# A change to a kernel

A Trainium2 kernel in raw Bass for eight cores. Each change is traced through the code before it is run; then its result is given, and at the end why.

## The inputs

From the reference program:

~~~python
kernel_name = 'mk_seq_postln_d1_jaxref_2048_37e4fd'
def setup_inputs(seed: int = 0):
    np.random.seed(seed)
    _w = jnp.asarray
    def _L0_attn_setup():
        import jax, jax.numpy as jnp
        import numpy as np
        D_MODEL = 2048
        HEADS = 16
        HEAD_DIM = D_MODEL // HEADS
        key = jax.random.key(seed)
        k1, k2, k3 = jax.random.split(key, 3)
        B, S = (1, 2048)
        x = jax.random.normal(k1, (B, S, D_MODEL), dtype=jnp.float32)
        Wqkv_w = jax.random.normal(k2, (D_MODEL + 2 * HEAD_DIM, D_MODEL), dtype=jnp.float32) * D_MODEL ** (-0.5)
        Wqkv_b = jnp.zeros((D_MODEL + 2 * HEAD_DIM,), dtype=jnp.float32)
        out_w = jax.random.normal(k3, (D_MODEL, D_MODEL), dtype=jnp.float32) * D_MODEL ** (-0.5)
        out_b = jnp.zeros((D_MODEL,), dtype=jnp.float32)
        return {'x': x, 'Wqkv_w': Wqkv_w, 'Wqkv_b': Wqkv_b, 'out_w': out_w, 'out_b': out_b}
    _L0_attn_in = _L0_attn_setup()
    def _L0_ffn_setup():
        import jax, jax.numpy as jnp
        import numpy as np
        N_HEAD = 16
        N_EMBD = 2048
        R = 8
        HEAD_DIM = N_EMBD // N_HEAD
        D_STD = HEAD_DIM - R
        THRESHOLD = 0.1
        B, T = (4, 1024)
        key = jax.random.key(seed)
        k1, k2, k3, k4, k5 = jax.random.split(key, 5)
        fused_dim = 2 * N_HEAD * D_STD + N_EMBD + 2 * N_HEAD * R
        x = jax.random.normal(k1, (B, T, N_EMBD), dtype=jnp.float32)
        Wa = jax.random.normal(k2, (N_EMBD, fused_dim), dtype=jnp.float32) * 0.02
        Wp = jax.random.normal(k3, (N_EMBD, N_EMBD), dtype=jnp.float32) * 0.02
        w_std = jax.random.uniform(k4, (N_HEAD,), dtype=jnp.float32, minval=0.3, maxval=0.7)
        w_rec = jax.random.uniform(k5, (N_HEAD,), dtype=jnp.float32)
        return {'x': x, 'Wa': Wa, 'Wp': Wp, 'w_std': w_std, 'w_rec': w_rec}
    _L0_ffn_in = _L0_ffn_setup()
    _d = {
        "L0_attn_x": _L0_attn_in["x"],
        "L0_attn_Wqkv_w": _L0_attn_in["Wqkv_w"],
        "L0_attn_Wqkv_b": _L0_attn_in["Wqkv_b"],
        "L0_attn_out_w": _L0_attn_in["out_w"],
        "L0_attn_out_b": _L0_attn_in["out_b"],
        "L0_ffn_Wa": _L0_ffn_in["Wa"],
        "L0_ffn_Wp": _L0_ffn_in["Wp"],
        "L0_ffn_w_std": _L0_ffn_in["w_std"],
        "L0_ffn_w_rec": _L0_ffn_in["w_rec"],
    }
    _x0 = _d["L0_attn_x"]
    _d["L0_attn_x"] = jax.random.normal(jax.random.fold_in(jax.random.key(seed), 1), (8, 2048, 2048), dtype=_x0.dtype)
    del _x0
    return _d
~~~

## The kernel

This version passes the check below. Parts that the changes do not touch are left out, as marked.

~~~python
import math
import contextlib
from collections import namedtuple
import numpy as np
import concourse.bass as bass
import concourse.mybir as mybir
from concourse.bass_utils import run_bass_kernel_spmd
F32 = mybir.dt.float32
BF16 = mybir.dt.bfloat16
AF = mybir.ActivationFunctionType
ALU = mybir.AluOpType
AX = mybir.AxisListType
S = 2048
D = 2048
H = 16
NCH = D // 128
NJ = S // 128
NW = S // 512
ISQ = 1.0 / math.sqrt(128.0)
EPS = 1e-5
SCRATCH = 8192
CONST0 = SCRATCH + 544
A0 = CONST0 + 2496
SLOT = 16384
R0 = A0 + 9 * SLOT
N_PT = 5
N_CF = 6
N_RB = 4
N_REC = 4
class Once:
    def __init__(self, engine):
        self.engine = engine
        self.top = {}
    def wait_ge(self, semaphore, count):
        if self.top.get(semaphore.name, 0) < count:
            self.engine.wait_ge(semaphore, count)
            self.top[semaphore.name] = count
Step = namedtuple("Step", "a n k first last pieces diag")
Block = namedtuple("Block", "a n w size steps sb i head")
def full_pieces(c):
    return [(c, 0, 0, 512), (c + 1, 0, 512, 512)]
STEPS = []
BLOCKS = []
for _u in range(32):
    for _i in range(2):
        _w, _T = _u // 8, 2 * (_u // 8) + _i
        _n = len(BLOCKS)
        _g = len(STEPS)
        for _k in range(_T + 1):
            _d = _k == _T
            _pc = [(2 * _k, 0, 0, 512), (2 * _k + 1, 256, 512, 256)] if _d else full_pieces(2 * _k)
            STEPS.append(Step(0, _n, _k, _k == 0, _d, _pc, _d))
        BLOCKS.append(Block(0, _n, _w, _T, range(_g, len(STEPS)), _u, _i, 2 * (_u % 8)))
NG1 = len(STEPS)
for _h in range(H):
    for _w in range(NW):
        _n = len(BLOCKS)
        _g = len(STEPS)
        for _k in range(2 * _w):
            STEPS.append(Step(1, _n, _k, _k == 0, False, full_pieces(2 * _k), False))
        STEPS.append(Step(1, _n, 2 * _w, _w == 0, False, [(4 * _w, 0, 0, 512), (4 * _w + 1, 128, 512, 384)], True))
        STEPS.append(Step(1, _n, 2 * _w + 1, False, True, [(4 * _w + 2, 256, 0, 256), (4 * _w + 3, 384, 256, 128)], True))
        BLOCKS.append(Block(1, _n, _w, _w, range(_g, len(STEPS)), None, None, _h))
NG = len(STEPS)
NB = len(BLOCKS)
NB1 = 64
def head_first(h):
    return BLOCKS[NB1 + 4 * h].steps[0]
def head_last(h):
    return BLOCKS[NB1 + 4 * h + 3].steps[-1]
def sb_last(u):
    return BLOCKS[2 * u + 1].steps[-1]
def wide_sums(n):
    return BLOCKS[n].size >= (2 if BLOCKS[n].a == 0 else 1)
def sums_of(g):
    s = STEPS[g]
    size = BLOCKS[s.n].size
    if s.a == 0:
        if size == 0:
            return 3
        if size == 1:
            return 1 if s.k == 0 else 3
    if s.a == 1 and size == 0:
        return 2 if s.k == 0 else 3
    if s.k == 0:
        return 0
    if not s.diag:
        return 1
    return 3 if s.last else 2
SUMS = [sums_of(g) for g in range(NG)]
SUM_TOP = []
for _g in range(NG):
    SUM_TOP.append(SUMS[_g] + (SUM_TOP[-1] if _g else 0))
PT_SUMMED = [SUM_TOP[g] if SUMS[g] else SUM_TOP[g] + 1 for g in range(NG)]
MASKED = [g for g in range(NG) if STEPS[g].diag]
MASK_NO = {g: i + 1 for i, g in enumerate(MASKED)}
SHIFTS = [("sb", u) for u in range(32)]
BLOCK_SHIFT = [n // 2 for n in range(NB1)]
for _h in range(H):
    if _h in (0, H - 1):
        SHIFTS.append(("early", _h))
        SHIFTS.append(("late", _h))
        BLOCK_SHIFT += [len(SHIFTS) - 2] * 3 + [len(SHIFTS) - 1]
    else:
        SHIFTS.append(("head", _h))
        BLOCK_SHIFT += [len(SHIFTS) - 1] * 4
SHIFT_NO = {s: i for i, s in enumerate(SHIFTS)}
SHIFT_END = [max(BLOCKS[n].steps[-1] for n in range(NB) if BLOCK_SHIFT[n] == i) for i in range(len(SHIFTS))]
UNIT = 0.2157
GROUPS = []
GROUP_NO = {}
TICKS = []
class Tick:
    def __init__(self):
        self.tags = []
        self.todo = []
        self.start = 0.0
    def cost(self):
        t = 0.0
        for tag in self.tags:
            if tag[0] == "unit":
                t += UNIT
            elif tag[0] in ("scores", "values"):
                t += sum(max(UNIT * p[3] / 512, 0.128) for p in STEPS[tag[1]].pieces)
            else:
                t += 0.25
        return t
def units(group):
    gi = len(GROUPS)
    GROUPS.append(group)
    GROUP_NO[group] = gi
    return [("unit", gi, c) for c in range(NCH)]
def lone_ticks(groups):
    for group in groups:
        t = Tick()
        t.tags = units(group)
        TICKS.append(t)
def step_ticks(steps, groups, n_fill=None, begin=0):
    stream = [u for group in groups for u in units(group)]
    n_fill = n_fill or len(steps)
    done = 0
    for k, g in enumerate(steps):
        t = Tick()
        upto = len(stream) * min(max(k + 1 - begin, 0), n_fill - begin) // (n_fill - begin)
        t.tags = stream[done:upto]
        done = upto
        if g + 2 < NG and STEPS[g + 2].a == STEPS[g].a:
            t.tags.append(("scores", g + 2))
        t.tags.append(("values", g))
        TICKS.append(t)
def queries_of(p, w):
    return [("Q", 2 * p, w), ("Q", 2 * p + 1, w)]
def tiles_of(w):
    return [("O1", 4 * w + n // 4, n % 4) for n in range(16)]
def first_fill(u):
    w, p = divmod(u, 8)
    if w == 0:
        if p < 6:
            return queries_of(p, 1) + queries_of(p + 2, 0)
        return [("K", 0, 1), ("V", 0, 1)] if p == 6 else queries_of(6, 1)
    tiles = tiles_of(w - 1)
    if w == 1:
        share = [0, 3, 3, 3, 3, 4, 0, 0]
        out = {0: queries_of(7, 1), 6: [("K", 0, 2), ("V", 0, 2)]}.get(p, [])
        later = queries_of(0, 2) + queries_of(2, 2) if p == 6 else queries_of(1, 2) + queries_of(3, 2)
        return out + tiles[sum(share[:p]):sum(share[:p + 1])] + (later if p >= 6 else [])
    if w == 2:
        share = [0, 3, 3, 3, 3, 4, 0, 0]
        first = {0: queries_of(4, 2), 1: queries_of(5, 2), 2: queries_of(6, 2), 3: queries_of(7, 2),
                 6: [("K", 0, 3), ("V", 0, 3)] + queries_of(0, 3),
                 7: queries_of(1, 3) + queries_of(2, 3)}.get(p, [])
        return first + tiles[sum(share[:p]):sum(share[:p + 1])]
    share = [0, 1, 2, 2, 2, 2, 4, 3]
    first = queries_of(p + 3, 3) if p < 5 else []
    return first + tiles[sum(share[:p]):sum(share[:p + 1])]
def weight_major(h):
    return [(kind, h, w) for kind in "qkv" for w in range(NW)]
def window(h, w):
    return [(kind, h, w) for kind in "qkv"]
lone_ticks([("K", 0, 0), ("V", 0, 0)] + [("Q", h, 0) for h in range(4)])
TICKS[4].tags.insert(8, ("stat", 0))
TICKS[5].tags.insert(0, ("spread", 0))
TICKS[5].tags += [("scores", 0), ("scores", 1)]
for _u in range(32):
    _at = len(TICKS)
    step_ticks(range(BLOCKS[2 * _u].steps[0], sb_last(_u) + 1), first_fill(_u))
    if _u + 1 < 32:
        TICKS[_at + (1 if _u >= 8 else 0)].tags.insert(0, ("stat", _u + 1))
        TICKS[_at + (4 if _u >= 8 else 1)].tags.insert(0, ("spread", _u + 1))
MID0 = len(TICKS)
lone_ticks([("k", 0, 0), ("q", 0, 0), ("k", 0, 1), ("q", 0, 1)] + [("O1", 12 + j, 0) for j in range(4)]
           + [("v", 0, 0), ("v", 0, 1)] + [("O1", 12 + j, ew) for j in range(4) for ew in range(1, 4)]
           + window(0, 2))
TICKS[-1].tags.insert(8, ("stat", SHIFT_NO[("early", 0)]))
TICKS[-1].tags += [("spread", SHIFT_NO[("early", 0)]), ("scores", NG1), ("scores", NG1 + 1)]
HEAD_TICK = []
for _h in range(H):
    HEAD_TICK.append(len(TICKS))
    _steps = range(head_first(_h), head_last(_h) + 1)
    if _h == 0:
        _wm = weight_major(1)
        step_ticks(_steps, _wm[0:3] + window(0, 3) + _wm[3:])
    elif _h < H - 2:
        step_ticks(_steps, weight_major(_h + 1))
    elif _h == H - 2:
        step_ticks(_steps, window(H - 1, 0) + window(H - 1, 1) + window(H - 1, 2), 17)
    else:
        step_ticks(_steps[:8], window(H - 1, 3))
        step_ticks(_steps[8:], [("O2", n // 4, n % 4) for n in range(8)], None, 2)
lone_ticks([("O2", n // 4, n % 4) for n in range(8, 64)])
for _ in range(6):
    TICKS.append(Tick())
GROUP_TICK = {}
for _i, _t in enumerate(TICKS):
    for _tag in _t.tags:
        if _tag[0] == "unit" and _tag[2] == NCH - 1:
            GROUP_TICK[GROUPS[_tag[1]]] = _i
STEP_TICK = {_tag[1]: _i for _i, _t in enumerate(TICKS) for _tag in _t.tags if _tag[0] == "values"}
for _s, _key in enumerate(SHIFTS):
    if _key[0] == "late":
        _i = GROUP_TICK[("k", _key[1], 3)]
    elif _key[0] == "head":
        _i = GROUP_TICK[("k", _key[1], 3)]
    elif _key == ("early", H - 1):
        _i = GROUP_TICK[("k", H - 1, 2)]
    else:
        continue
    TICKS[_i + 1].tags.insert(0, ("stat", _s))
    TICKS[_i + 2].tags.insert(0, ("spread", _s))
def clock():
    t = 0.0
    for tick in TICKS:
        tick.start = t
        t += max(tick.cost(), 0.95 if any(x[0] == "values" for x in tick.tags) else 0.0)
        if not tick.tags:
            t += 3.0
def at_time(us):
    for i, tick in enumerate(TICKS):
        if tick.start >= us:
            return i
    return len(TICKS) - 1
clock()
SUM_TICK = {}
for _n in range(NB):
    _i = at_time(TICKS[STEP_TICK[BLOCKS[_n].steps[-1]] + 1].start + 2.6)
    while sum(tag[0] in ("stat", "spread", "rowsum") for tag in TICKS[_i].tags) > 1:
        _i += 1
    _at = 0
    if any(tag[0] in ("stat", "spread", "rowsum") for tag in TICKS[_i].tags):
        _at = max([m + 1 for m, tag in enumerate(TICKS[_i].tags) if tag[0] == "unit"] + [1])
        _at = max([_at] + [m + 1 for m, tag in enumerate(TICKS[_i].tags) if tag[0] == "rowsum"])
    TICKS[_i].tags.insert(_at, ("rowsum", _n))
    SUM_TICK[_n] = _i
clock()
def do(i, what):
    TICKS[i].todo.append(what)
def start(i):
    return TICKS[i].start
CF_BUF = [n % (N_CF + 4) if n < 16 else (n - 16) % N_CF for n in range(NB)]
CF_PREV = [max([m for m in range(n) if CF_BUF[m] == CF_BUF[n]], default=None) for n in range(NB)]
NORM_TICK = {}
for _n in range(NB):
    _i = SUM_TICK[_n]
    do(_i, ("rr", _n))
    _late = _n < 56 and _n % 16 < 13
    do(max(_i + 1, at_time(start(_i) + (8.0 if _late else 6.0 if _n < 56 else 3.5))), ("rb", _n))
    _at = at_time(start(_i) + (26.0 if _late else 16.0 if _n < 56 else 11.0))
    NORM_TICK[_n] = max(_at, NORM_TICK[_n - 1] if _n else 0)
    do(NORM_TICK[_n], ("norm", _n))
for _n in range(NB):
    if CF_PREV[_n] is not None:
        assert NORM_TICK[CF_PREV[_n]] <= STEP_TICK[BLOCKS[_n].steps[-1]], _n
def load_of(group):
    kind, h, w = group
    if kind in ("K", "V", "Q"):
        return (kind, h, 0 if kind == "Q" and w == 1 else w)
    return (kind, h)
LOADS = []
LOAD_END = {}
for _g in GROUPS:
    if _g[0] not in ("O1", "O2"):
        if load_of(_g) not in LOADS:
            LOADS.append(load_of(_g))
        LOAD_END[load_of(_g)] = _g
NW1 = sum(1 for _l in LOADS if len(_l) == 3)
ROOM_END = {}
ENTRY = {}
LOAD_COUNT = {}
LOAD_ROOM = {}
N_LOADED = [0] * 6
BO_TICK = None
for _n, _l in enumerate(LOADS):
    _may = [0, 1, 2, 3]
    if _n < NW1 and GROUP_TICK[LOAD_END[_l]] <= STEP_TICK[sb_last(6)]:
        _may += [4, 5]
    elif _n >= NW1 + 4:
        _may += [5]
    _free = {e: -1 if e not in ROOM_END else GROUP_TICK[ROOM_END[e]] for e in _may}
    if _n >= NW1 and 5 in _may and ROOM_END[5][0] in ("K", "V", "Q"):
        _free[5] = MID0 + 11
    _e = min(_may, key=lambda e: (_free[e], e))
    ENTRY[_l] = _e
    LOAD_ROOM[_l] = ROOM_END.get(_e)
    ROOM_END[_e] = LOAD_END[_l]
    N_LOADED[_e] += 1
    LOAD_COUNT[_l] = N_LOADED[_e]
    if _n >= 6:
        if _e == 5 and _n >= NW1 and LOAD_ROOM[_l][0] in ("K", "V", "Q"):
            FIRST_OF_5 = _l
            do(MID0 + 8, ("weights", _l))
        else:
            do(max(_free[_e], 0), ("weights", _l))
BO_ROOM = [max((LOAD_END[_l] for _l in LOADS[:NW1] if ENTRY[_l] == e), key=lambda g: GROUP_TICK[g]) for e in (4, 5)]
do(max(GROUP_TICK[g] for g in BO_ROOM) + 1, ("bo",))
Z_BUF = {}
for _j in range(NJ):
    Z_BUF[(0, _j)] = {12: 2, 13: 3, 14: 0, 15: 1}.get(_j, _j % 2)
    Z_BUF[(1, _j)] = 4 + _j % 4
Z_USE = {}
for _k in Z_BUF:
    Z_USE[_k] = 1 + sum(1 for m in Z_USE if Z_BUF[m] == Z_BUF[_k])
PREV_TILE = {}
for _k in Z_USE:
    PREV_TILE[_k] = next((m for m in Z_USE if Z_BUF[m] == Z_BUF[_k] and Z_USE[m] == Z_USE[_k] - 1), None)
TILE_NO = {(a, j): a * NJ + j for a in (0, 1) for j in range(NJ)}
for _a in (0, 1):
    for _j in range(NJ):
        _o = "O1" if _a == 0 else "O2"
        _i = max(GROUP_TICK[(_o, _j, ew)] for ew in range(4)) + 1
        _i += 1 if _i + 4 < len(TICKS) else 0
        do(_i, ("ln", _a, _j))
        _i += 1
        do(_i, ("rstd", _a, _j))
        do(_i, ("apply", _a, _j))
        do(_i, ("store", _a, _j))
        if _a == 0:
            do(_i, ("cast", _j))
        _first = min(GROUP_TICK[(_o, _j, ew)] for ew in range(4))
        _prev = [m for m in Z_USE if Z_BUF[m] == Z_BUF[(_a, _j)] and Z_USE[m] == Z_USE[(_a, _j)] - 1]
        if _prev:
            _oo = "O1" if _prev[0][0] == 0 else "O2"
            _l = max(GROUP_TICK[(_oo, _prev[0][1], ew)] for ew in range(4)) + 3
            _l = at_time(start(_l) + 6.0)
        elif _a == 0 and _j < 2:
            _l = STEP_TICK[BLOCKS[2 * (8 + _j)].steps[0]] + 3
        elif _a == 0:
            _l = MID0 + 1
        elif _j < 2:
            _l = HEAD_TICK[H - 1] + 2 + _j
        else:
            _l = GROUP_TICK[("v", H - 1, 3)] + 1
        assert _l <= _first, (_a, _j)
        do(_l, ("z", _a, _j))
        if _a == 0:
            for _e in range(4):
                do(GROUP_TICK[("O1", _j, _e if _j < 12 else 0)] - 1, ("bias", _j, _e))
TURN_ROOM = [("Q", H - 1, 2), ("Q", H - 1, 3), ("O1", 11, 3), ("O1", 15, 0)]
_free = 0.0
for _j in range(NJ):
    _i = max(GROUP_TICK[("O1", _j, ew)] for ew in range(4)) + 3
    _t = max(start(_i) + 9.0, start(GROUP_TICK[TURN_ROOM[_j // 4]] + 1), _free)
    _gap = 3.5 if _j < 8 else 2.25
    _free = _t + 4 * _gap
    for _q in range(4):
        do(at_time(_t + _gap * _q), ("turn", _j, _q))
for _g in GROUPS:
    if _g[0] in ("V", "v"):
        do(GROUP_TICK[_g], ("vturn", _g))
def sb_tick(u, k=0):
    return STEP_TICK[BLOCKS[2 * u].steps[0]] + k
for _i in range(4):
    do(sb_tick(9 + _i, 3), ("x", 2, _i))
    do(sb_tick(14 + _i, 3), ("x", 3, _i))
for _n in range(16):
    _u, _k = 1 + _n // 2, 2 * (_n % 2)
    do(sb_tick(_u, _k), ("wo", _n // 4, _n % 4))
for _e in range(4):
    for _i in range(4):
        do(GROUP_TICK[("v", H - 1, _e)] + 1 + _i, ("wp", _e, _i))
for _h in range(H):
    if _h == 0:
        do(sb_tick(31, 10), ("blend", 0))
    elif _h == 1:
        do(HEAD_TICK[0] - 4, ("blend", 1))
    else:
        do(HEAD_TICK[_h - 2] + 12, ("blend", _h))
ACT_OUT_NO = {g: i + 1 for i, g in enumerate(g for g in GROUPS if g[0] in ("K", "V", "Q", "q", "k", "v"))}
EVICT_NO = {g: i + 1 for i, g in enumerate(g for g in GROUPS if g[0] in ("O1", "O2"))}
TURN_GROUPS = [g for g in GROUPS if g[0] in ("V", "v")]
VTURN_NO = {g: i for i, g in enumerate(TURN_GROUPS)}
MISC = [tag for t in TICKS for tag in t.tags if tag[0] in ("stat", "spread", "rowsum")]
MISC_NO = {tag: i + 1 for i, tag in enumerate(MISC)}
for _i, _t in enumerate(TICKS):
    for _tag in _t.tags:
        if _tag[0] == "values" and STEPS[_tag[1]].last and STEPS[_tag[1]].n >= 2:
            assert SUM_TICK[STEPS[_tag[1]].n - 2] <= _i
def build_program():
    nc = bass.Bass("TRN2", target_bir_lowering=False, dynamic_dma_scratch_size=SCRATCH)
    x_d = nc.dram_tensor("x", [S, D], F32, kind="ExternalInput")
    xT_d = nc.dram_tensor("xT", [NW, 128, NCH, 512], F32, kind="ExternalInput")
    wq_d = nc.dram_tensor("wq", [18, 128, NCH * 128], F32, kind="ExternalInput")
    bqk_d = nc.dram_tensor("bqk", [128, 18], F32, kind="ExternalInput")
    wo_d = nc.dram_tensor("wo", [4, 128, H * 512], F32, kind="ExternalInput")
    bo_d = nc.dram_tensor("bo", [1, D], F32, kind="ExternalInput")
    wqk_d = nc.dram_tensor("wqk", [H, 2, 128, NCH * 128], F32, kind="ExternalInput")
    wv_d = nc.dram_tensor("wv", [H, 128, NCH * 128], F32, kind="ExternalInput")
    wp_d = nc.dram_tensor("wp", [4, 128, H * 512], F32, kind="ExternalInput")
    csel_d = nc.dram_tensor("csel", [128, H], F32, kind="ExternalInput")
    wrec_d = nc.dram_tensor("wrecb", [128, H], F32, kind="ExternalInput")
    out_d = nc.dram_tensor("out", [S, D], F32, kind="ExternalOutput")
    x2_d = nc.dram_tensor("x2_res", [S, D], F32, kind="Internal")
    xb_d = nc.dram_tensor("xb_res", [S, D], BF16, kind="Internal")
    rr_d = nc.dram_tensor("rr_res", [NB, 512], F32, kind="Internal")
    def at(name, shape, dt, off):
        return nc.alloc_sbuf_tensor_at(name, shape, dt, offset=off)
    cpos = [CONST0]
    def const(name, shape, dt):
        size = 4 if dt == F32 else 2
        for n in shape[1:]:
            size *= n
        off = cpos[0]
        cpos[0] += (size + 31) // 32 * 32
        assert cpos[0] <= A0
        return at(name, shape, dt, off)
    bqk = const("bqk_sb", [128, 18], F32)
    bqs = const("bqs", [128, H], F32)
    csel = const("csel_sb", [128, H], F32)
    wrecb = const("wrec_sb", [128, H], F32)
    colk = const("colk", [128, H], F32)
    colq = const("colq", [128, H], F32)
    m01 = const("m01", [128, H], F32)
    ltmp = const("ltmp", [128, NCH * 8], F32)
    ident = const("ident", [128, 128], BF16)
    quad = const("quad", [128, 32], F32)
    rsum = [const(f"rsum{i}", [128, 32], F32) for i in range(2)]
    recip = [const(f"recip{i}", [16, 32], F32) for i in range(N_REC)]
    mhat = [const(f"mhat{i}", [128, 1], BF16) for i in range(2)]
    mbias_all = const("mbias", [128, 4], F32)
    mbias = [mbias_all[:, i:i + 1] for i in range(4)]
    small = [const(f"small{i}", [128, 8], F32) for i in range(2)]
    zsum_all = const("zs4", [128, 16], F32)
    zsq_all = const("zq4", [128, 16], F32)
    zsum4 = [zsum_all[:, 4 * i:4 * i + 4] for i in range(4)]
    zsq4 = [zsq_all[:, 4 * i:4 * i + 4] for i in range(4)]
    mhalf = const("mhalf", [128, 1], F32)
    def slot(name, i):
        return at(name, [128, SLOT // 2], BF16, A0 + i * SLOT)
    xw = [slot(f"xw{i}", i) for i in range(2)]
    x2T = [slot(f"x2T{w}", [0, 1, 2, 5][w]) for w in range(NW)]
    wp = [slot(f"wp{e}", [0, 1, 2, 5][e]) for e in range(4)]
    ctx1 = [slot(f"ctx1_{i}", 2 + i) for i in range(2)]
    ctx2 = [slot(f"ctx2_{w}", [6, 7, 8, 3][w]) for w in range(NW)]
    wo = [slot(f"wo{e}", 5 + e) for e in range(4)]
    WS0 = A0 + 4 * SLOT
    def row(name, off, cols, dt):
        return at(name, [128, cols], dt, R0 + off)
    ws = [at(f"ws{i}", [128, NCH * 128], BF16, WS0 + 4096 * i) for i in range(4)]
    ws += [row(f"ws{4 + i}", 8192 + 4096 * i, NCH * 128, BF16) for i in range(2)]
    kT = row("kT", 0, S, BF16)
    v1 = row("v1", 4096, S, BF16)
    bo = row("bo_sb", 8192, D, F32)
    pt = [row(f"pt{i}", 16384 + 2048 * i, 1024, BF16) for i in range(N_PT)]
    acc = row("acc", 26624, 1024, F32)
    cf = [row(f"cf{i}", 30720 + 2048 * i if i < 4 else 62464 + 2048 * (i - 4), 512, F32) for i in range(N_CF)]
    cf += [row(f"cf{N_CF + i}", 51200 + 2048 * i, 512, F32) for i in range(4)]
    rb = [row(f"rb{i}", 38912 + 2048 * i if i < 2 else 66560 + 2048 * (i - 2), 512, F32) for i in range(N_RB)]
    z = [row("z0", 43008, D, F32), row("z1", 51200, D, F32), row("z2", 16384, D, F32), row("z3", 24576, D, F32),
         row("z4", 0, D, F32), row("z5", 8192, D, F32), at("z6", [128, D], F32, WS0), at("z7", [128, D], F32, WS0 + 8192)]
    k2 = [row("k2_0", 0, S, BF16), row("k2_1", 43008, S, BF16)]
    q2 = [row("q2_0", 4096, S, BF16), row("q2_1", 47104, S, BF16)]
    v2 = [row("v2_0", 8192, S, BF16), row("v2_1", 51200, S, BF16)]
    vT = [row(f"vT{i}", 59392 + 1024 * i, 512, BF16) for i in range(2)]
    sqs = row("sqs", 61440, 512, BF16)
    with contextlib.ExitStack() as es:
        def ps(name, cols):
            return es.enter_context(nc.psum_tensor(name, [128, cols], F32))
        s_ps = [ps("s_ps0", 1024), ps("s_ps1", 1024)]
        pj = [ps("pj0", 512), ps("pj1", 512)]
        c_ps = ps("c_ps", 512)
        misc = ps("misc", 512)
        def sem(name):
            return es.enter_context(nc.semaphore(name))
        bias_in, csel_in, wrec_in = sem("bias_in"), sem("csel_in"), sem("wrec_in")
        x_in = [[sem(f"x_in{w}_{i}") for i in range(4)] for w in range(NW)]
        ws_in = [sem(f"ws_in{i}") for i in range(6)]
        bo_in = sem("bo_in")
        wo_in = [sem(f"wo_in{i}") for i in range(4)]
        wp_in = [sem(f"wp_in{i}") for i in range(4)]
        z_in = [sem(f"z_in{i}") for i in range(8)]
        bias_added = [sem(f"bias_added{i}") for i in range(4)]
        z_out = [sem(f"z_out{i}") for i in range(8)]
        cast_out = [sem(f"cast_out{i}") for i in range(4)]
        turned = [sem(f"turned{i}") for i in range(4)]
        v_turned = [sem(f"v_turned{i}") for i in range(2)]
        rec_out = [sem(f"rec_out{i}") for i in range(N_REC)]
        rec_in = [sem(f"rec_in{i}") for i in range(N_RB)]
        const_ok, cols_ok, pool_ok = sem("const_ok"), sem("cols_ok"), sem("pool_ok")
        proj_done, score_done, value_done, misc_done = (sem("proj_done"), sem("score_done"), sem("value_done"),
                                                        sem("misc_done"))
        exp_done, act_out, ctx_out, square_done = sem("exp_done"), sem("act_out"), sem("ctx_out"), sem("square_done")
        sum_done, misc_out, evict_done = sem("sum_done"), sem("misc_out"), sem("evict_done")
        ln_step, ln_done, blend_step, blend_done = sem("ln_step"), sem("ln_done"), sem("blend_step"), sem("blend_done")
        masked, norm_done, rstd_done = sem("masked"), sem("norm_done"), sem("rstd_done")
        def tile_finished(eng, a, j):
            b, n = Z_BUF[(a, j)], Z_USE[(a, j)]
            eng.wait_ge(z_out[b], 16 * n)
            if a == 0:
                eng.wait_ge(cast_out[b], 16 * n)
        def q_ready(eng, n):
            b = BLOCKS[n]
            if b.a == 0:
                for h in (b.head, b.head + 1):
                    eng.wait_ge(act_out, ACT_OUT_NO[("Q", h, b.w)])
            else:
                eng.wait_ge(act_out, ACT_OUT_NO[("q", b.head, b.w)])
        def k_ready(eng, b, w):
            eng.wait_ge(act_out, ACT_OUT_NO[("K", 0, w) if b.a == 0 else ("k", b.head, w)])
        def v_ready(eng, b, w):
            n = VTURN_NO[("V", 0, w) if b.a == 0 else ("v", b.head, w)]
            eng.wait_ge(v_turned[n % 2], 16 * (n // 2 + 1))
        def query_tiles(w):
            return ctx1[w % 2][:, :].rearrange("p (j h f) -> p j h f", j=4, h=H)
        def bias_over(eng):
            for b in range(4):
                eng.wait_ge(bias_added[b], 4 * max(Z_USE[k] for k in Z_USE if Z_BUF[k] == b))
        def queries(b, q0, n):
            if b.a == 0:
                tiles = query_tiles(b.w)[:, 2 * b.i + q0 // 256:2 * b.i + 2, b.head:b.head + 2, :]
                return tiles if n == 512 else tiles[:, 0]
            return q2[b.head % 2][:, b.w * 512 + q0:b.w * 512 + q0 + n]
        def keys(b):
            return kT if b.a == 0 else k2[b.head % 2]
        def probs_ok(eng, g):
            if g in MASK_NO:
                eng.wait_ge(masked, MASK_NO[g])
            else:
                eng.wait_ge(exp_done, g + 1)
        with nc.Block() as block:
            @block.tensor
            def _(t):
                seen = Once(t)
                def unit(gi, c):
                    group = GROUPS[gi]
                    kind = group[0]
                    if c == 0:
                        if gi >= 2:
                            prev = GROUPS[gi - 2]
                            if prev in ACT_OUT_NO:
                                seen.wait_ge(act_out, ACT_OUT_NO[prev])
                            else:
                                seen.wait_ge(evict_done, EVICT_NO[prev])
                        if kind in ("O1", "O2"):
                            j = group[1]
                            if kind == "O1":
                                seen.wait_ge(norm_done, 16 * (j // 4) + 14 + j % 4 // 2 + 1)
                                seen.wait_ge(wo_in[group[2]], 64)
# ... lines 557 to 574 left out
                    else:
# ... lines 576 to 578 left out
                        lhs = src[:, o:o + 128]
                        rhs = (wo if kind == "O1" else wp)[ew][:, c * 512:(c + 1) * 512]
                    ins = t.matmul(pj[gi % 2][:, :], lhs, rhs, start=(c == 0), stop=(c == NCH - 1))
                    if c == NCH - 1:
                        ins.then_inc(proj_done, 1)
                def scores(g):
                    st = STEPS[g]
                    b = BLOCKS[st.n]
                    if st.first:
                        q_ready(seen, st.n)
                    if g >= 2:
                        seen.wait_ge(exp_done, g - 1)
                    for (c, q0, o, n) in st.pieces:
                        k_ready(seen, b, c // 4)
                        ins = t.matmul(s_ps[g % 2][:, o:o + n], keys(b)[:, c * 128:(c + 1) * 128], queries(b, q0, n),
                                       start=True, stop=True)
                    ins.then_inc(score_done, 1)
                def values(g):
                    st = STEPS[g]
                    b = BLOCKS[st.n]
                    vb = v1 if b.a == 0 else v2[b.head % 2]
                    if st.first and st.n > 0:
                        seen.wait_ge(ctx_out, st.n)
                    probs_ok(seen, g)
                    for m, (c, q0, o, n) in enumerate(st.pieces):
                        v_ready(seen, b, c // 4)
                        ins = t.matmul(c_ps[:, q0:q0 + n], vb[:, c * 128:(c + 1) * 128], pt[g % N_PT][:, o:o + n],
                                       start=(st.first and m == 0), stop=(st.last and m == 1))
                    ins.then_inc(value_done, 1)
                def sample(s):
                    kind, m = SHIFTS[s]
                    if kind == "sb":
                        w = m // 8
                        k_ready(seen, BLOCKS[2 * m], w)
                        q_ready(seen, 2 * m)
                        lhs = kT[:, 0:(w + 1) * 512:4 * (w + 1)]
                        rhs = query_tiles(w)[:, :, 2 * (m % 8):2 * (m % 8) + 2, 0:128:4]
                    else:
                        qb, kb = q2[m % 2], k2[m % 2]
                        w = 2 if kind == "early" else 3
                        k_ready(seen, BLOCKS[NB1 + 4 * m], w)
                        q_ready(seen, NB1 + 4 * m + w)
                        lhs = {"early": qb[:, 0:1536:12], "late": qb[:, 1536:2048:4], "head": qb[:, 0:2048:16]}[kind]
                        rhs = kb[:, 0:1536:6] if kind == "early" else kb[:, 0:2048:8]
                    t.matmul(misc[:, 0:256], lhs, rhs, start=True, stop=True).then_inc(misc_done, 1)
                def spread(s):
                    seen.wait_ge(const_ok, 1)
                    seen.wait_ge(pool_ok, 2)
                    t.matmul(misc[:, 0:128], mhat[s % 2][:, 0:1].broadcast_to([128, 128]), ident[:, :],
                             start=True, stop=True).then_inc(misc_done, 1)
                def row_sum(n):
                    g = BLOCKS[n].steps[-1]
                    seen.wait_ge(sum_done, SUM_TOP[g])
                    seen.wait_ge(const_ok, 5)
                    halves = 2 if wide_sums(n) else 1
                    for i in range(halves):
                        ins = t.matmul(misc[0:16, 0:32], rsum[n % 2][:, i * 16:(i + 1) * 16], quad[:, :],
                                       start=(i == 0), stop=(i == halves - 1))
                    ins.then_inc(misc_done, 1)
# ... lines 638 to 655 left out
            def _(s):
                seen = Once(s)
                def project_out(gi):
# ... lines 659 to 681 left out
                    else:
                        seen.wait_ge(cols_ok, 2)
                        if h >= 2:
                            g = BLOCKS[NB1 + 4 * (h - 2) + w].steps[-1] if kind == "q" else head_last(h - 2)
                            seen.wait_ge(score_done, g + 1)
                        elif h == 0:
# ... lines 688 to 708 left out
                def context(n):
                    if CF_PREV[n] is not None:
                        seen.wait_ge(norm_done, CF_PREV[n] + 1)
                    seen.wait_ge(value_done, BLOCKS[n].steps[-1] + 1)
                    s.copy(cf[CF_BUF[n]][:, :], c_ps[:, :]).then_inc(ctx_out, 1)
                def square(gi):
                    kind, j, ew = GROUPS[gi]
                    b = Z_BUF[(0 if kind == "O1" else 1, j)]
                    n = EVICT_NO[GROUPS[gi]]
                    seen.wait_ge(evict_done, n)
                    if n > 1:
                        seen.wait_ge(square_done, n - 1)
                    if kind == "O1" and ew == 0 and Z_USE[(0, j)] > 1 or kind == "O2" and ew == 0 and j >= 4:
                        seen.wait_ge(ln_step, 5 * TILE_NO[PREV_TILE[(0 if kind == "O1" else 1, j)]] + 5)
                    s.activation(sqs[:, :], z[b][:, ew * 512:(ew + 1) * 512], AF.Square,
                                 accum_out=zsq4[b % 4][:, ew:ew + 1]).then_inc(square_done, 1)
# ... lines 725 to 729 left out
                for tick in TICKS:
                    waiting, older, evicted = older, evicted, []
                    for tag in tick.tags:
                        if tag[0] == "unit" and tag[2] == NCH - 1:
                            if GROUPS[tag[1]] in ACT_OUT_NO:
                                project_out(tag[1])
                            else:
                                evicted.append(tag[1])
                    for tag in tick.tags:
                        if tag[0] == "values" and STEPS[tag[1]].last:
                            context(STEPS[tag[1]].n)
                    for tag in tick.tags:
# ... lines 742 to 746 left out
            def _(v):
# ... lines 748 to 762 left out
                def sums(g):
                    st = STEPS[g]
                    size = BLOCKS[st.n].size
                    p, top = pt[g % N_PT], SUM_TOP[g] - SUMS[g]
                    before = pt[(g - 1) % N_PT]
# ... lines 768 to 772 left out
                    if g == NG1:
                        tile_finished(seen, 0, 13)
                    if st.a == 0 and size == 0:
                        v.tensor_add(acc[:, 256:512], p[:, 256:512], p[:, 512:768]).then_inc(sum_done, 1)
                        turn_sums(st.n, p[:, 0:256], 0, 8)
                        seen.wait_ge(sum_done, top + 1)
                        turn_sums(st.n, acc[:, 256:512], 8, 16)
                        return
                    if st.a == 0 and size == 1 and st.k == 0:
                        v.tensor_add(acc[:, 0:512], p[:, 0:512], p[:, 512:1024]).then_inc(sum_done, 1)
                        return
                    if st.a == 0 and st.diag:
                        v.tensor_add(acc[:, 0:512], acc[:, 0:512], p[:, 0:512]).then_inc(sum_done, 1)
                        o = 256 if size == 1 else 768
# ... lines 787 to 789 left out
                        seen.wait_ge(sum_done, top + 2)
                    elif st.a == 1 and size == 0 and st.first:
                        v.tensor_copy(acc[:, 0:512], p[:, 0:512]).then_inc(sum_done, 1)
                        seen.wait_ge(sum_done, top + 1)
                        v.tensor_add(acc[:, 128:512], acc[:, 128:512], p[:, 512:896]).then_inc(sum_done, 1)
                        return
                    elif st.a == 1 and size == 0:
                        v.tensor_add(acc[:, 256:512], acc[:, 256:512], p[:, 0:256]).then_inc(sum_done, 1)
                        seen.wait_ge(sum_done, top + 1)
# ... lines 799 to 817 left out
                def turn_sums(n, src, lo, hi):
                    if n >= 2:
                        seen.wait_ge(misc_done, MISC_NO[("rowsum", n - 2)])
                    v.reduce_sum(rsum[n % 2][:, lo:hi], src.rearrange("p (b j) -> p b j", j=32), axis=AX.X,
                                 apply_transpose=True).then_inc(sum_done, 1)
                def evict(gi):
                    kind, j, ew = GROUPS[gi]
                    a = 0 if kind == "O1" else 1
                    b, n = Z_BUF[(a, j)], Z_USE[(a, j)]
                    seen.wait_ge(proj_done, gi + 1)
                    if a == 0:
                        seen.wait_ge(bias_added[b], 4 * (n - 1) + ew + 1)
                    else:
                        seen.wait_ge(z_in[b], 16 * n)
                    zc = z[b][:, ew * 512:(ew + 1) * 512]
                    v.scalar_tensor_tensor(zc, pj[gi % 2][:, :], 1.0, zc, op0=ALU.mult, op1=ALU.add,
                                           accum_out=zsum4[b % 4][:, ew:ew + 1]).then_inc(evict_done, 1)
                def add_bias(j, ew):
                    b = Z_BUF[(0, j)]
                    zc = z[b][:, ew * 512:(ew + 1) * 512]
                    seen.wait_ge(bo_in, 16)
                    seen.wait_ge(z_in[b], 16 * Z_USE[(0, j)])
                    v.tensor_add(zc, zc, bo[:, ew * 512:(ew + 1) * 512]).then_inc(bias_added[b], 1)
                def moments(a, j):
                    b, no = Z_BUF[(a, j)], TILE_NO[(a, j)]
                    m, n = small[no % 2], 5 * no
                    kind = "O1" if a == 0 else "O2"
                    top = max(EVICT_NO[(kind, j, ew)] for ew in range(4))
                    seen.wait_ge(evict_done, top)
                    if no >= 2:
# ... lines 848 to 860 left out
                def apply(a, j):
                    b, no = Z_BUF[(a, j)], TILE_NO[(a, j)]
                    m = small[no % 2]
                    seen.wait_ge(rstd_done, no + 1)
                    v.tensor_scalar(z[b][:, :], z[b][:, :], m[:, 1:2], m[:, 5:6], op0=ALU.add,
                                    op1=ALU.mult).then_inc(ln_done, 1)
# ... lines 867 to 893 left out
                for tick in TICKS:
                    ahead = True
                    for tag in tick.tags:
                        if tag[0] == "unit":
                            ahead = False
                        elif tag[0] in ("stat", "spread", "rowsum") and ahead:
                            read_misc(tag)
                    for tag in tick.tags:
# ... lines 902 to 904 left out
                    for tag in tick.tags:
                        if tag[0] == "unit":
                            ahead = False
                        elif tag[0] in ("stat", "spread", "rowsum") and not ahead:
                            read_misc(tag)
                        if tag[0] == "unit" and tag[2] == NCH - 1 and GROUPS[tag[1]] in EVICT_NO:
                            evict(tag[1])
                    for what in tick.todo:
# ... lines 913 to 921 left out
            def _(p):
# ... lines 923 to 938 left out
                def normalise(n):
                    b = BLOCKS[n]
                    seen.wait_ge(ctx_out, n + 1)
                    seen.wait_ge(rec_in[n % N_RB], 16 * (n // N_RB + 1))
                    if b.a == 0:
                        dst = ctx1[b.w % 2][:, :].rearrange("p (j h f) -> p j h f", j=4, h=H)
                        dst = dst[:, 2 * b.i:2 * b.i + 2, b.head:b.head + 2, :]
                        src = cf[CF_BUF[n]][:, :].rearrange("p (j h f) -> p j h f", j=2, h=2)
                        by = rb[n % N_RB][:, :].rearrange("p (j h f) -> p j h f", j=2, h=2)
                    else:
                        seen.wait_ge(proj_done, GROUP_NO[("O1", NJ - 1, 3)] + 1)
                        dst = ctx2[b.w][:, :].rearrange("p (j h f) -> p j h f", j=4, h=H)[:, :, b.head, :]
                        src = cf[CF_BUF[n]][:, :].rearrange("p (j f) -> p j f", j=4)
                        by = rb[n % N_RB][:, :].rearrange("p (j f) -> p j f", j=4)
                    p.tensor_mul(dst, src, by).then_inc(norm_done, 1)
                def rstd(a, j):
                    no = TILE_NO[(a, j)]
                    m = small[no % 2]
                    seen.wait_ge(const_ok, 1)
                    seen.wait_ge(ln_step, 5 * no + 5)
                    p.tensor_tensor(m[:, 5:6], m[:, 4:5], mhalf[:, :], op=ALU.pow).then_inc(rstd_done, 1)
                def cast(j):
                    b = Z_BUF[(0, j)]
                    seen.wait_ge(ln_done, TILE_NO[(0, j)] + 1)
                    p.dma_start(xb_d[j * 128:(j + 1) * 128, :], z[b][:, :]).then_inc(cast_out[b], 16)
                def load_weights(load):
                    e = ENTRY[load]
                    if LOAD_ROOM[load] is not None:
                        seen.wait_ge(proj_done, GROUP_NO[LOAD_ROOM[load]] + 1)
                    if load == FIRST_OF_5:
# ... lines 969 to 976 left out
                def load_x(w, i):
                    if w >= 2:
                        seen.wait_ge(proj_done, GROUP_NO[("Q", H - 1, w - 2)] + 1)
                    p.dma_start(xw[w % 2][:, i * 2048:(i + 1) * 2048].rearrange("p (c s) -> p c s", c=4),
                                xT_d[w, :, 4 * i:4 * i + 4, :]).then_inc(x_in[w][i], 16)
                def load_wo(e, i):
                    p.dma_start(wo[e][:, i * 2048:(i + 1) * 2048],
                                wo_d[e, :, i * 2048:(i + 1) * 2048]).then_inc(wo_in[e], 16)
                def load_wp(e, i):
                    seen.wait_ge(proj_done, GROUP_NO[("v", H - 1, e)] + 1)
                    p.dma_start(wp[e][:, i * 2048:(i + 1) * 2048],
                                wp_d[e, :, i * 2048:(i + 1) * 2048]).then_inc(wp_in[e], 16)
# ... lines 989 to 1001 left out
                for tick in TICKS:
                    tags = [tag for tag in tick.tags if tag[0] == "values"]
                    for tag in tags:
                        if tag[1] + 1 < NG and STEPS[tag[1] + 1].a == STEPS[tag[1]].a:
                            mask(tag[1] + 1)
                    for tag in tick.tags:
                        if tag in (("scores", 0), ("scores", NG1)):
                            mask(tag[1])
                    for what in tick.todo:
# ... lines 1011 to 1018 left out
                        elif what[0] == "x":
                            load_x(what[1], what[2])
                        elif what[0] == "wo":
                            load_wo(what[1], what[2])
                        elif what[0] == "wp":
                            load_wp(what[1], what[2])
                for b in range(8):
                    seen.wait_ge(z_out[b], 16 * max(Z_USE[k] for k in Z_USE if Z_BUF[k] == b))
            @block.sync
            def _(y):
                seen = Once(y)
                def store_sums(n):
                    seen.wait_ge(misc_out, MISC_NO[("rowsum", n)])
                    y.dma_start(rr_d[n, :].rearrange("(b j) -> b j", b=16),
                                recip[n % N_REC][:, :]).then_inc(rec_out[n % N_REC], 16)
                def load_sums(n):
                    seen.wait_ge(rec_out[n % N_REC], 16 * (n // N_REC + 1))
                    if n >= N_RB:
                        seen.wait_ge(norm_done, n - N_RB + 1)
                    y.dma_start(rb[n % N_RB][:, :],
                                rr_d[n:n + 1, :].broadcast_to([128, 512])).then_inc(rec_in[n % N_RB], 16)
                def turn_values(group):
# ... lines 1041 to 1054 left out
                def load_z(a, j):
                    b = Z_BUF[(a, j)]
                    if PREV_TILE[(a, j)] is not None:
                        tile_finished(seen, *PREV_TILE[(a, j)])
                    elif a == 0 and b >= 2:
                        seen.wait_ge(value_done, NG1)
                        seen.wait_ge(sum_done, SUM_TOP[NG1 - 1])
# ... lines 1062 to 1074 left out
                def store(a, j):
                    b = Z_BUF[(a, j)]
                    seen.wait_ge(ln_done, TILE_NO[(a, j)] + 1)
                    y.dma_start((x2_d if a == 0 else out_d)[j * 128:(j + 1) * 128, :],
                                z[b][:, :]).then_inc(z_out[b], 16)
                def turn(j, q):
                    w = j // 4
                    seen.wait_ge(proj_done, GROUP_NO[TURN_ROOM[w]] + 1)
                    seen.wait_ge(cast_out[Z_BUF[(0, j)]], 16 * Z_USE[(0, j)])
                    if j >= 4:
                        seen.wait_ge(turned[j % 4], 64 * w)
                    dst = x2T[w][:, q * 2048:(q + 1) * 2048].rearrange("p (c s) -> p c s", c=4)
                    dst = dst[:, :, j % 4 * 128:(j % 4 + 1) * 128]
                    src = xb_d[j * 128:(j + 1) * 128, q * 512:(q + 1) * 512]
                    y.dma_start(dst, src.rearrange("p (c f) -> p c f", c=4),
                                transpose=True).then_inc(turned[j % 4], 16)
# ... lines 1091 to 1093 left out
                for tick in TICKS:
                    for what in tick.todo:
                        if what[0] == "rr":
                            store_sums(what[1])
                        elif what[0] == "rb":
                            load_sums(what[1])
                        elif what[0] == "vturn":
# ... lines 1101 to 1111 left out
                for b in range(8):
                    seen.wait_ge(z_out[b], 16 * max(Z_USE[k] for k in Z_USE if Z_BUF[k] == b))
    return nc
_NC_CACHE = None
def kernel(L0_attn_x, L0_attn_Wqkv_w, L0_attn_Wqkv_b, L0_attn_out_w, L0_attn_out_b,
           L0_ffn_Wa, L0_ffn_Wp, L0_ffn_w_std, L0_ffn_w_rec):
    global _NC_CACHE
    if _NC_CACHE is None:
        _NC_CACHE = build_program()
# ... lines 1121 to 1130 left out
    def chunked(a):
        n = a.shape[1]
        return np.ascontiguousarray(
            a.reshape(NCH, 128, n).transpose(1, 0, 2)).reshape(128, NCH * n)
# ... lines 1135 to 1144 left out
    base = {
        "wq": np.stack([chunked(wqT[:, e * 128:(e + 1) * 128]) for e in range(18)]),
        "bqk": np.ascontiguousarray(bqkv.reshape(18, 128).T),
        "wo": np.stack([chunked(woT[:, e * 512:(e + 1) * 512]) for e in range(4)]),
        "bo": np.ascontiguousarray(np.asarray(L0_attn_out_b, dtype=f)[None, :]),
        "wqk": np.stack(heads),
        "wv": np.stack([chunked(wa[:, 3840 + g * 128:3840 + (g + 1) * 128]) for g in range(H)]),
        "wp": np.stack([chunked(wp[:, e * 512:(e + 1) * 512]) for e in range(4)]),
        "csel": np.concatenate([np.broadcast_to(wstd[None, :], (120, H)),
                                np.broadcast_to(wrec[None, :], (8, H))], axis=0).copy(),
        "wrecb": np.ascontiguousarray(np.broadcast_to(wrec[None, :], (128, H))),
    }
    in_maps = []
# ... lines 1158 to 1167 left out
~~~

## The check

Each version is built for the chip and then run in the instruction-level simulator with its race detector on. The run must end, and the outputs must be finite and agree with the reference within bounds. A version can fail by a data race, a semaphore race, a deadlock, NaN or inf, wrong values, a read of memory that it has not written, or a refusal by the build. The simulator fills memory that was never written with NaN and refuses most reads of bytes that still belong to an earlier tile.

## Change 1, to the kernel above

~~~diff
--- before.py
+++ after.py
@@ -157,13 +157,13 @@
     if w == 0:
         if p < 6:
             return queries_of(p, 1) + queries_of(p + 2, 0)
-        return [("K", 0, 1), ("V", 0, 1)] if p == 6 else queries_of(6, 1)
+        return [("Q", 12, 1), ("K", 0, 1), ("V", 0, 1)] if p == 6 else [("Q", 13, 1), ("Q", 14, 1)]
     tiles = tiles_of(w - 1)
     if w == 1:
-        share = [0, 3, 3, 3, 3, 4, 0, 0]
-        out = {0: queries_of(7, 1), 6: [("K", 0, 2), ("V", 0, 2)]}.get(p, [])
-        later = queries_of(0, 2) + queries_of(2, 2) if p == 6 else queries_of(1, 2) + queries_of(3, 2)
-        return out + tiles[sum(share[:p]):sum(share[:p + 1])] + (later if p >= 6 else [])
+        share = [0, 3, 4, 4, 4, 1, 0, 0]
+        later = {0: [("Q", 15, 1)], 5: [("K", 0, 2), ("V", 0, 2)], 6: queries_of(0, 2) + queries_of(1, 2),
+                 7: queries_of(2, 2) + queries_of(3, 2)}.get(p, [])
+        return tiles[sum(share[:p]):sum(share[:p + 1])] + later
     if w == 2:
         share = [0, 3, 3, 3, 3, 4, 0, 0]
         first = {0: queries_of(4, 2), 1: queries_of(5, 2), 2: queries_of(6, 2), 3: queries_of(7, 2),
@@ -369,11 +369,12 @@
 def sb_tick(u, k=0):
     return STEP_TICK[BLOCKS[2 * u].steps[0]] + k
 for _i in range(4):
-    do(sb_tick(9 + _i, 3), ("x", 2, _i))
-    do(sb_tick(14 + _i, 3), ("x", 3, _i))
+    do(sb_tick(9 + _i, 3 if _i < 3 else 0), ("x", 2, _i))
+    do(sb_tick(16 + _i, 3), ("x", 3, _i))
+WO_AT = [(1, 0), (1, 2), (2, 1), (3, 0), (3, 2), (4, 0), (4, 2), (5, 1), (6, 0), (6, 2), (7, 0), (7, 2), (8, 1), (8, 4),
+         (9, 0), (9, 2)]
 for _n in range(16):
-    _u, _k = 1 + _n // 2, 2 * (_n % 2)
-    do(sb_tick(_u, _k), ("wo", _n // 4, _n % 4))
+    do(sb_tick(*WO_AT[_n]), ("wo", _n // 4, _n % 4))
 for _e in range(4):
     for _i in range(4):
         do(GROUP_TICK[("v", H - 1, _e)] + 1 + _i, ("wp", _e, _i))
~~~

### Trace

1. The hunks.
 - `first_fill`, w = 0: superblock 6 gets Q(12,1), K(0,1), V(0,1), and superblock 7 gets Q(13,1), Q(14,1). Touches `GROUPS`, the `ws` entries and tick lengths.
 - `first_fill`, w = 1: superblock 8 keeps only Q(15,1). The tile share becomes 0,3,4,4,4,1,0,0, K(0,2)/V(0,2) move to superblock 13, and the Q(.,2) order changes. Touches `z`, `wo`, `pj`, `proj_done`, `evict_done` and every tick placed by time.
 - `x` loads: window 2's last chunk moves to (12,0), and window 3 starts at superblock 16. Touches `xw`, `x_in`.
 - `wo` loads: a new table `WO_AT`, up to (9,2). Touches slots 5 to 8 and `wo_in`.

2. Is every group still made once, and early enough? Window 1 has heads 0..11 in superblocks 0..5, 12 in 6, 13 and 14 in 7, and 15 in 8. Window 2 has heads 0..7 in 14 and 15, and 8..15 in 16..19. Tiles: 3+4+4+4+1 = 16. K(0,1) and K(0,2) still come before superblocks 8 and 16. Complete.

3. Weight entries by hand. K0,V0,Q0..Q3 take 0..5, Q4/Q5 take 0/1, Q6/Q7 2/3, Q8/Q9 4/5, Q10/Q11 0/1, Q12/Q13 2/3. Q14/Q15 end after `sb_last(6)`, so they are limited to 0..3 and take 0/1. K1/V1 take 4/5. K(0,2) takes 2 (room Q(12,1)), V(0,2) takes 3, and Q(0,2), Q(1,2) take 0, 1. Q12 may now use 4 or 5, but entry 2 frees earlier (superblock 3 against 4). `bo` overlays entries 4/5 and is placed after superblock 6. The body of `load_weights` is partly left out; its printed wait is on the computed room.

4. `x` loads: `load_x(2, i)` waits for Q(15,0), which is in superblock 5. `load_x(3, i)` waits for Q(15,1), in superblock 8, and is issued from 16. K(0,2) runs in 13 after the last chunk at (12,0), and K(0,3) in 22 after (19,3). Nothing is inverted.

5. `wo` loads: superblocks 1..7 have three ticks (k = 0..2) and 8, 9 have seven, so all `WO_AT` pairs exist. `wo[3]` is issued by (9,2) and first used by O1(0,3), in superblock 10. Slots 5..8 have no earlier tenant.

6. The `z` asserts. O1(0,3) ends at superblock 10, tick 1. Adding 3 ticks and 6 us gives (11,0), and O1(2,0) ends at (11,3). Tile 3: O1(1,3) ends at (11,1), giving (12,0), and O1(3,0) ends at (12,3). Both hold.

7. Superblock 8 lost 16 units and so became shorter, while norms are placed by time. Does the norm that O1(0,0) needs still come early enough? The unit waits `seen.wait_ge(norm_done, 16 * (j // 4) + 14 + j % 4 // 2 + 1)`, which is 15 for j = 0, so `normalise(14)` must have run. O1(0,0) is the first unit of superblock 9, tick 0.

8. Costs: full step 0.4314, diagonal 0.2157+0.128 = 0.3437, unit 0.2157.
 - Superblock 7: tick 0 is 10 units + stat + 0.3437 + 0.3437 = 3.09. Tick 1 is 11 units + spread + 0.8628 = 3.49, or 3.74 with rowsum 13.
 - Block 14's last step is tick 0, so its rowsum goes to the first tick at or after start(tick 1)+2.6, which is (7,2). That tick costs 2.3727+0.4314+0.3437+0.25 = 3.40.
 - Superblock 8, new: step work 5.69, 16 units 3.45, stat and spread 0.5, rowsums 15 and 16 0.5, in all 10.14. No tick is under 0.95.

9. Block 14 has n % 16 = 14, so it uses 16.0 us: `at_time(start(_i) + (26.0 if _late else 16.0 if _n < 56 else 11.0))`. Counted from the start of (7,2), (9,0) starts at 13.54. Tick (9,0) holds 6 units + 0.775 = 2.07, so (9,1) starts at 15.61. Tick (9,1) has 7 units, stat and 0.863, so (9,2) starts at 18.23. The norm of block 14 therefore lands at (9,2).
 Before the change superblock 8 had 32 units: 13.59 in all, so (9,0) started at 16.99, past 16, and the norm fell at (9,0).

10. Can the Pool engine reach (9,2) while TensorE is held at (9,0)? Superblock 9 begins with block 18, T = 2: steps 0 and 1 full, step 2 diagonal. In the Pool loop the masks come first in a tick: `mask(tag[1] + 1)`, then `for what in tick.todo`. At (9,1) the values tag is step 1, so the mask is for step 2. That mask works on exp output of step 2, which needs its scores. The scores come from `t.tags.append(("scores", g + 2))` in tick (9,0), behind that tick's units, hence behind the `norm_done` wait. The body of `mask` and the TensorE dispatch loop are left out, but masking step 2 must wait for its exp, and tags are listed units first.

11. The ring: TensorE at (9,0) waits for `norm_done` 15. Pool at (9,1) waits for the exp of step 2, before `normalise(14)` at (9,2). ScalarE waits for the scores of step 2, which TensorE has queued behind its wait. The Trainium skill's overview states that each engine has its own instruction stream and synchronises only by semaphores, so nothing breaks this ring. In the earlier version the norm was in the todo of (9,0), ahead of that mask.

12. Does an assert stop the build sooner? `NORM_TICK[CF_PREV[_n]] <= STEP_TICK[...]`: block 16 needs norm 10, placed at (7,2), by (8,2). Block 17 needs norm 11, at (8,5), by (8,6). Block 18 needs norm 12: start(6,2)+26, with (9,0) at 24.84 and (9,1) at 26.91, so (9,1), by (9,2). All hold, so the import gets past these. They compare with values ticks and do not look at the O1 wait.

13. Weighing: loads, weight entries, `z` and `x` all close. The shortened superblock 8 moves `normalise(14)` two ticks past the unit that needs it, behind a mask that needs scores queued after that unit. The margin is about 2.5 us, more than any rounding in the sums. The forecast is a deadlock, on every schedule, at the first O1 unit.

Verdict before the run: it deadlocks (chance of passing: 6 in 100).

### Result

The version deadlocked.

~~~text
DeadlockException: Deadlock detected!
simulate(): machine quiescent with 5 timeline(s) still parked — deadlock:
  Core 0: PE waits for PL, PL waits for ACT, ACT waits for PE.
  Core 0: PE is stuck at I-1065 (EventSemaphore, just before kernel.py:582): norm_done (Sem191) is 12 and must be >= 15. PL I-18166 (TensorTensor, kernel.py:954) would add 1, but comes 4 instructions after I-18162, where PL is stuck; 115 more instructions would add to it.
  Core 0: PL is stuck at I-18162 (EventSemaphore, just before kernel.py:933): exp_done (Sem179) is 33 and must be >= 34. ACT I-11304 (Activation, kernel.py:708) would add 1, but comes 1 instruction after I-11303, where ACT is stuck; 574 more instructions would add to it.
  Core 0: ACT is stuck at I-11303 (EventSemaphore, just before kernel.py:708): score_done (Sem176) is 33 and must be >= 34. PE I-1075 (Matmult, kernel.py:594) would add 1, but comes 10 instructions after I-1065, where PE is stuck; 574 more instructions would add to it.
  Core 0: DVE is stuck at I-14659 (EventSemaphore, just before kernel.py:755): misc_done (Sem178) is 37 and must be >= 38. PE I-1080 (Matmult, kernel.py:624) would add 1, but comes 15 instructions after I-1065, where PE is stuck; 190 more instructions would add to it.
  Core 0: SP is stuck at I-19246 (EventSemaphore, just before kernel.py:1033): misc_out (Sem184) is 37 and must be >= 39. DVE I-14660 (TensorReduce, kernel.py:755) would add 1, but comes 1 instruction after I-14659, where DVE is stuck; 190 more instructions would add to it.
~~~

## Trying a fix

Steps 9 to 12 found it. PE's `norm_done` 12 of 15 is the O1(0,0) wait; PL's `exp_done` 33 of 34 is the mask of step 33, ahead of `normalise(12)`; ACT's `score_done` closes the ring. The repair bounds each norm's tick by its reader's first unit, in every window.

~~~diff
--- before.py
+++ after.py
@@ -259,4 +259,9 @@
 CF_BUF = [n % (N_CF + 4) if n < 16 else (n - 16) % N_CF for n in range(NB)]
 CF_PREV = [max([m for m in range(n) if CF_BUF[m] == CF_BUF[n]], default=None) for n in range(NB)]
+UNIT_TICK = {}
+for _i, _t in enumerate(TICKS):
+    for _tag in _t.tags:
+        if _tag[0] == "unit":
+            UNIT_TICK.setdefault(GROUPS[_tag[1]], _i)
 NORM_TICK = {}
 for _n in range(NB):
@@ -267,4 +272,7 @@
     _at = at_time(start(_i) + (26.0 if _late else 16.0 if _n < 56 else 11.0))
     NORM_TICK[_n] = max(_at, NORM_TICK[_n - 1] if _n else 0)
+    if _n < NB1:
+        _o1 = ("O1", 4 * (_n // 16) + (2 if _n % 16 == 15 else 0), 0)
+        NORM_TICK[_n] = min(NORM_TICK[_n], UNIT_TICK[_o1] - 1)
     do(NORM_TICK[_n], ("norm", _n))
 for _n in range(NB):
~~~

Norms 12, 13 and 14 move to the last tick of superblock 8, before any mask of superblock 9. Their reciprocal loads stand earlier: block 14's about 6 us after (7,2), against 13.54 us for (9,0). Order stays monotone, and the bound should bind nowhere else. The remaining risk is a second fault in the moved weight, `x` or `wo` loads, or in left-out waits that the early stop hid; the trace found those in order. Chance of passing: 82 in 100.

The patched version passed the check.

The pass confirms that the ring is gone and that no later load hid a fault; it was not run on a chip. The patch cures the fault and keeps the change whole. It gives up the delay of norms 12 to 14. "each norm's tick", "in every window" is too wide: `if _n < NB1` leaves the second attention's norms placed by time alone. The `rb` ticks are not bounded either, and could be.

## Why change 1 failed

The deciding rule, from the code and the message: an in-order engine must not wait for a count that needs its own later instruction. By recount the kernel above had norms 12 to 14 in (9,0), ahead of the mask; only the length of superblock 8 put them there. These are real semaphore waits, and the Trainium skill's hang guide lists unsatisfiable waits as a usual cause, so a chip would hang too (not run).

The trace in hindsight. The forecast of a deadlock was right. Steps 7 to 11 decided it. Step 6 is false in two places that decide nothing: tick (10,4) carries a spread and rowsum 20 and costs 3.22, and (10,5) costs 2.80, so 6 us after the start of (10,4) the `z` load of tile 2 falls at (10,6), not (11,0), and that of tile 3 likewise at (11,6), not (12,0); both asserts hold all the more. The account was incomplete: step 13 blames `normalise(14)` alone, while step 12 had already placed norm 12 in (9,1), behind the same mask, and `norm_done` stopped at 12. Step 10 rested on the left-out bodies of `mask` and the dispatch loop; the result confirms the exp wait and the order of units before scores. Step 3 leaned partly on left-out `load_weights`; the patched version keeps those loads as the change placed them, and its pass bears the step out.

To carry over. When fill work moves between ticks of a schedule that places other engines' work by estimated time, recompute those ticks, and check that each wait on PE precedes nothing that its producer must first pass, such as an earlier mask that needs later scores.
